# A change to a kernel

A Trainium2 kernel in raw Bass. Each change is traced through the code before it is run; then its result is given, and at the end why.

## The inputs

From the reference program:

~~~python
kernel_name = 'mk_xattn_seq_d4_seqx_r4_3f62eb'
~~~

The reference program's inputs, by name, type and shape:

~~~text
x: float32 [8, 512, 256]
ctx_768: float32 [8, 64, 192]
L0_xattn_Wq1: float32 [256, 1024]
L0_xattn_Wk1: float32 [256, 1024]
L0_xattn_Wv1: float32 [256, 1024]
L0_xattn_Wo1: float32 [1024, 256]
L0_xattn_bo1: float32 [256]
L0_xattn_Wq2: float32 [256, 1024]
L0_xattn_Wk2: float32 [192, 1024]
L0_xattn_Wv2: float32 [192, 1024]
L0_xattn_Wo2: float32 [1024, 256]
L0_xattn_bo2: float32 [256]
L0_xattn_Wp: float32 [256, 2048]
L0_xattn_bp: float32 [2048]
L0_xattn_W2: float32 [1024, 256]
L0_xattn_b2: float32 [256]
L0_xattn_g1: float32 [256]
L0_xattn_be1: float32 [256]
L0_xattn_g2: float32 [256]
L0_xattn_be2: float32 [256]
L0_xattn_g3: float32 [256]
L0_xattn_be3: float32 [256]
L1_xattn_pre_w1: float32 [192, 256]
L1_xattn_pre_w2: float32 [256, 256]
L1_xattn_norm_w: float32 [4, 256]
L1_xattn_in_proj_w: float32 [4, 1024, 256]
L1_xattn_conv_w: float32 [4, 512, 4]
L1_xattn_conv_b: float32 [4, 512]
L1_xattn_x_proj_w: float32 [4, 48, 512]
L1_xattn_dt_proj_w: float32 [4, 512, 16]
L1_xattn_dt_proj_b: float32 [4, 512]
L1_xattn_A_log: float32 [4, 512, 16]
L1_xattn_D_param: float32 [4, 512]
L1_xattn_out_proj_w: float32 [4, 256, 512]
L1_xattn_final_norm_w: float32 [256]
L2_xattn_ln1_w: float32 [256]
L2_xattn_ln1_b: float32 [256]
L2_xattn_ln2_w: float32 [192]
L2_xattn_ln2_b: float32 [192]
L2_xattn_ln3_w: float32 [256]
L2_xattn_ln3_b: float32 [256]
L2_xattn_Wq: float32 [256, 256]
L2_xattn_Wkv: float32 [192, 512]
L2_xattn_Wproj: float32 [256, 256]
L2_xattn_bproj: float32 [256]
L2_xattn_W1: float32 [256, 1024]
L2_xattn_b1: float32 [1024]
L2_xattn_W2: float32 [1024, 256]
L2_xattn_b2: float32 [256]
L3_xattn_Wq: float32 [256, 256]
L3_xattn_bq: float32 [256]
L3_xattn_Wk: float32 [256, 192]
L3_xattn_bk: float32 [256]
L3_xattn_Wv: float32 [256, 192]
L3_xattn_bv: float32 [256]
L3_xattn_Wd: float32 [256, 256]
L3_xattn_bd: float32 [256]
L3_xattn_g_q: float32 [256]
L3_xattn_be_q: float32 [256]
L3_xattn_g_kv: float32 [192]
L3_xattn_be_kv: float32 [192]
~~~

## The kernel

This version passes the check below. Parts that the changes do not touch are left out, as marked.

~~~python
from contextlib import ExitStack
import concourse.bass as bass
from concourse import mybir
F32 = mybir.dt.float32
ALU = mybir.AluOpType
ACT = mybir.ActivationFunctionType
AX = mybir.AxisListType
P = 128
B, T, D, DC = 8, 512, 256, 192
PRE, S1 = 64, 576
KD = D // P
M = 64
# ... lines 13 to 18 stand in the diff
CROWS = (P, DC - P)
VEC_SIZES = [
    ("bo1", 2), ("bo2", 2), ("bp", 16), ("b2_0", 2), ("g1", 2), ("be1", 2), ("g2", 2), ("be2", 2), ("g3", 2), ("be3", 2),
    ("final", 2),
    ("l1w", 2), ("l1b", 2), ("l2w", 2), ("l2b", 2), ("l3w", 2), ("l3b", 2), ("bproj", 2), ("b1", 8), ("b2_2", 2),
    ("bq", 2), ("bk", 2), ("bv", 2), ("bd", 2), ("gq", 2), ("beq", 2), ("gkv", 2), ("bekv", 2),
# ... lines 25 to 31 left out
class Count:
    def __init__(self, n=0):
        self.before, self.n = 0, n
    def __call__(self, ahead=0):
        return self.before + (self.n + ahead)
    def add(self, k=1):
        self.n += k
    def round(self, i, share, start=0):
        self.before, self.n = i * share + start, 0
class Core:
    def __init__(self, nc, ctx, dram):
        self.nc, self.ctx, self.dram = nc, ctx, dram
        sb = lambda name, shape: ctx.enter_context(nc.sbuf_tensor(name, shape, F32))
        self.X = sb("X", [P, KD, B, S1])
        self.C = sb("C", [P, 2, B * M])
        self.vec = sb("vec", [P, NVEC])
        self.ident = sb("ident", [P, P])
        self.mean_d = sb("mean_d", [P, P])
        self.mean_c = sb("mean_c", [P, P])
        self.weights = [sb("weights0", [P, 8192]), sb("weights1", [P, 8192])]
        self.work = sb("work", [P, 25728])
        self.banks = ctx.enter_context(nc.psum_tensor("banks", [P, 8, 512], F32))
        self.lane_v, self.lane_s = self.banks[:, 6, :], self.banks[:, 7, :]
# ... lines 55 to 61 stand in the diff
    def sem(self, name):
        return self.ctx.enter_context(self.nc.semaphore(name))
    def v(self, name, j=0, n=1):
        at = VEC[name][0] + j
        return self.vec[:, at:at + n]
# ... lines 67 to 75 left out
def wview(core, side, at, rows, n):
    return core.weights[side][:, at:at + rows * n].rearrange("p (k n) -> p k n", k=rows)
class Lanes:
    def __init__(self, core, stage):
        self.v_full, self.v_free = core.sem(f"{stage}_v_full"), core.sem(f"{stage}_v_free")
        self.s_full, self.s_free = core.sem(f"{stage}_s_full"), core.sem(f"{stage}_s_free")
class Norm:
    def __init__(self, core, stage):
        self.squared = core.sem(f"{stage}_squared")
        self.rstd = core.sem(f"{stage}_rstd")
        self.scaled = core.sem(f"{stage}_scaled")
        self.ready = core.sem(f"{stage}_normed")
def load_weights(e, core, side, parts):
    for at, src in parts:
        rows, cols = src.shape
        full = rows // P
# ... lines 92 to 100 left out
def norm_mean_pe(e, core, ln, V, x, mean, N):
    e.wait_ge(ln.v_free, V())
    for k, (r, ap) in enumerate(x):
        mm = e.matmul(core.lane_v[:, 0:N], mean[0:r, :], ap, start=(k == 0), stop=(k == len(x) - 1))
    mm.then_inc(ln.v_full, 1)
    V.add()
def norm_variance_pe(e, core, nm, ln, S, n, x, mean, squared, N):
    e.wait_ge(ln.s_free, S())
    e.wait_ge(nm.squared, n + 1)
    for k, (r, _) in enumerate(x):
        mm = e.matmul(core.lane_s[:, 0:N], mean[0:r, :], squared[0:r, k, :], start=(k == 0), stop=(k == len(x) - 1))
    mm.then_inc(ln.s_full, 1)
    S.add()
def norm_centre_dve(e, core, ln, V, x, centred, N):
    e.wait_ge(ln.v_full, V(1))
    for k, (r, ap) in enumerate(x):
        last = e.tensor_tensor(centred[0:r, k, :], ap, core.lane_v[0:r, 0:N], ALU.subtract)
    last.then_inc(ln.v_free, 1)
    V.add()
def norm_scale_dve(e, core, nm, ln, s_done, rows, centred, std, out, g):
    e.wait_ge(ln.s_free, s_done)
    for k, r in enumerate(rows):
        last = e.scalar_tensor_tensor(out=out[0:r, k, :], in0=centred[0:r, k, :], scalar=core.v(g, k)[0:r, :],
                                      in1=std[0:r, :], op0=ALU.mult, op1=ALU.mult)
    last.then_inc(nm.scaled, 1)
def norm_square_act(e, nm, ln, v_done, rows, centred, squared):
    e.wait_ge(ln.v_free, v_done)
    for k, r in enumerate(rows):
        last = e.activation(squared[0:r, k, :], centred[0:r, k, :], ACT.Square)
    last.then_inc(nm.squared, 1)
def norm_root_act(e, core, nm, ln, S, n, std, N):
    lane = core.lane_s[:, 0:N]
    e.wait_ge(ln.s_full, S(1))
    e.activation(lane, lane, ACT.Ln, bias=core.eps[:]).then_inc(nm.rstd, 1)
    e.wait_ge(nm.rstd, n + 1)
    e.activation(std, lane, ACT.Exp, scale=-0.5).then_inc(ln.s_free, 1)
    S.add()
def norm_bias_act(e, core, nm, n, rows, out, be):
    e.wait_ge(nm.scaled, n + 1)
    for k, r in enumerate(rows):
        last = e.activation(out[0:r, k, :], out[0:r, k, :], ACT.Identity, bias=core.v(be, k)[0:r, :])
    last.then_inc(nm.ready, 1)
def norm_pe(e, core, nm, ln, V, S, n, x, mean, squared, N):
    norm_mean_pe(e, core, ln, V, x, mean, N)
    norm_variance_pe(e, core, nm, ln, S, n, x, mean, squared, N)
def norm_dve(e, core, nm, ln, V, S, n, x, centred, std, out, g, N):
    norm_centre_dve(e, core, ln, V, x, centred, N)
    S.add()
    norm_scale_dve(e, core, nm, ln, S(), [r for r, _ in x], centred, std, out, g)
def norm_act(e, core, nm, ln, V, S, n, rows, centred, squared, std, out, be, N):
    V.add()
    norm_square_act(e, nm, ln, V(), rows, centred, squared)
    norm_root_act(e, core, nm, ln, S, n, std, N)
    norm_bias_act(e, core, nm, n, rows, out, be)
def batches(e, body):
    with e.Fori(0, B - 1) as b:
        body(b, True)
    body(B - 1, False)
# ... lines 159 to 165 left out
PAIRS = H0 // 2
def self_attention(core):
    at = 0
    normed, at = core.area(at, KD, T)
    centred, at = core.area(at, KD, T)
    squared, at = core.area(at, KD, T)
    std, at = core.area(at, T)
    q, at = core.area(at, 8, T)
    k_, at = core.area(at, 8, T)
    v_, at = core.area(at, 4, INNER)
    probs, at = core.area(at, 4, 2, T)
    probsT, at = core.area(at, 2, 4, T)
    nmax, at = core.area(at, 4, 2)
    sums, at = core.area(at, 4, 2)
    rsum, at = core.area(at, 4, 2)
    wq, wk, wv, wo = (wview(core, 0, 2048 * j, 2 if j < 3 else 8, INNER if j < 3 else D) for j in range(4))
    ln, nm = Lanes(core, "self"), Norm(core, "self")
    s_full = core.sem("self_scores")
    nmax_ready = core.sem("self_nmax")
    exp_done = core.sem("self_exp")
    rsum_ready = core.sem("self_rsum")
    p_ready = core.sem("self_probs")
    t_full = core.sem("self_t_full")
    tv_free, ts_free = core.sem("self_tv_free"), core.sem("self_ts_free")
    x_in = lambda b: [(P, core.X[:, k, b, PRE:S1]) for k in range(KD)]
    rows = [P] * KD
    MEAN_HEAD, VARIANCE_HEAD = 4, 8
    V_SHARE, S_SHARE = 12 + PAIRS // 2 + 1 + 2, 12 + PAIRS // 2 + 1
    v_done = lambda b: b * V_SHARE + (1 + 12 + MEAN_HEAD // 4 + 1)
    s_done = lambda b: b * S_SHARE + (1 + 12 + VARIANCE_HEAD // 4 + 1)
    with core.nc.Block() as block:
        @block.sync
        def _(e):
            d = core.dram
            load_weights(e, core, 1, [(0, d["L0_xattn_Wq2"]), (2048, d["L0_xattn_Wk2"]), (4096, d["L0_xattn_Wv2"]),
                                      (6144, d["L0_xattn_Wo2"])])
# ... lines 202 to 390 left out
        def _(e):
            with e.Fori(0, B) as b:
                for n in range(H0 * UNITS):
                    slot = n % (2 * UNITS)
                    e.wait_ge(rsum_ready, b * (H0 * UNITS) + (n + 1))
                    e.tensor_tensor(probs[:, slot], probs[:, slot], rsum[:, slot, :].unsqueeze(2).to_broadcast([P, 2, T]), ALU.mult) \
                        .then_inc(p_ready, 1)
def lanes_of(core, ln, V, S):
    return ((core.lane_v, ln.v_free, ln.v_full, V), (core.lane_s, ln.s_free, ln.s_full, S))
def norm_context(core, nth, g, be, out, squared, std):
    ln, nm = core.context_lanes, core.context_norm
# ... lines 402 to 406 left out
        def _(e):
            norm_pe(e, core, nm, ln, *counts(), nth, x, core.mean_c, squared, N)
        @block.vector
        def _(e):
            norm_dve(e, core, nm, ln, *counts(), nth, x, out, std, out, g, N)
        @block.scalar
        def _(e):
            e.preload_act_table_set("natural_log_exp_and_others")
            norm_act(e, core, nm, ln, *counts(), nth, CROWS, out, squared, std, out, be, N)
def cross_attention(core, name, side, weights, heads, width, norm, bias, ctx_norm, prefetch):
# ... lines 417 to 419 left out
    QT = T // P
    at = 0
    normed, at = core.area(at, KD, T)
    centred, at = core.area(at, KD, T)
    squared, at = core.area(at, KD, T)
    std, at = core.area(at, T)
    q, at = core.area(at, tiles, T)
    mixed, at = core.area(at, tiles, T)
    probs, at = core.area(at, QT, heads * M)
    probsT, at = core.area(at, chunks, T)
    kblk, at = core.area(at, tiles, hpt * M)
    vblk, at = core.area(at, chunks, P)
    kmask, at = core.area(at, hpt, M)
    vmask, at = core.area(at, per_tile, P)
    ctx2, at = core.area(at, 2, 2, M)
    rowmax, at = core.area(at, QT, heads)
    rowsum, at = core.area(at, QT, heads)
    if ctx_norm:
        context, at = core.area(at, 2, B * M)
        norm_context(core, 0, ctx_norm[0], ctx_norm[1], context, squared, std)
    else:
        context = core.C
    wq, wk, wv, wo = (wview(core, side, c, r, n) for c, r, n in weights)
    ln, nm = Lanes(core, name), Norm(core, name)
    masks_ready, vmask_ready = core.sem(f"{name}_kmask"), core.sem(f"{name}_vmask")
    ctx_ready = core.sem(f"{name}_ctx_ready")
    s_full = core.sem(f"{name}_scores")
    max_done, shifted = core.sem(f"{name}_max"), core.sem(f"{name}_shifted")
    exp_done = core.sem(f"{name}_exp")
    sum_done, rsum_ready = core.sem(f"{name}_sum"), core.sem(f"{name}_rsum")
    p_ready = core.sem(f"{name}_probs")
    t_full = core.sem(f"{name}_t_full")
    tv_free, ts_free = core.sem(f"{name}_tv_free"), core.sem(f"{name}_ts_free")
    V_GROUPS = inner // 512 if inner > 512 else 1
    v_cols = inner // V_GROUPS
    V_SHARE, S_SHARE = 1 + 1 + V_GROUPS + tiles + 2, 1 + tiles
    BEFORE = 1 + 1 + V_GROUPS
    v_start = lambda b: b * V_SHARE + (BEFORE - KD) if not isinstance(b, int) or b > 0 else BEFORE
    v_done = lambda b: v_start(b) + (tiles // 2 + 1)
    s_done = lambda b: b * S_SHARE + (1 + tiles // 2 + 1)
    v_round = lambda V, b: V.round(b, V_SHARE, BEFORE - KD) if not isinstance(b, int) or b > 0 else V.round(0, V_SHARE, BEFORE)
    rows = [P] * KD
    T_BANK = (4, 0, 2, 4)
    banks = core.banks
    out_bank = lambda m: ((core.lane_v, banks[:, 0, :]), (core.lane_s, banks[:, 1, :]))[m % 2][m // 2 % 2]
    k_bank, v_bank = banks[:, 2, :], (banks[:, 3, :], banks[:, 4, :])
    x_in = lambda b: [(P, core.X[:, k, b, PRE:S1]) for k in range(KD)]
    with core.nc.Block() as block:
        @block.sync
        def _(e):
            prefetch(e)
# ... lines 471 to 479 left out
            def bring_context(b):
                for j in range(2):
                    for k, r in enumerate(CROWS):
                        own = context[0:r, k, bass.ts(b, M)]
                        last = e.tensor_tensor(ctx2[0:r, k, j, :], own, core.one[0:r, 0:1].to_broadcast([r, M]), ALU.mult)
                last.then_inc(ctx_ready, 1)
# ... lines 486 to 607 left out
            def residual(b, m):
                e.wait_ge(ln.v_full, V(1))
                x = core.X[:, m, b, PRE:S1]
                e.scalar_tensor_tensor(out=x, in0=core.lane_v, scalar=core.v(bias, m), in1=x, op0=ALU.add, op1=ALU.add) \
                    .then_inc(ln.v_free, 1)
                V.add()
# ... lines 614 to 688 left out
def feed_forward(core, name, side, w1, w2, norm, b1, b2, gated, prefetch):
    at = 0
    normed, at = core.area(at, KD, T)
    centred, at = core.area(at, KD, T)
    squared, at = core.area(at, KD, T)
    std, at = core.area(at, T)
    hidden, at = core.area(at, 8, T)
    gate, at = core.area(at, 2, T)
    ln, nm = Lanes(core, name), Norm(core, name)
    gelu_done = core.sem(f"{name}_gelu")
    V_SHARE, S_SHARE = (1 + 8 + 2, 1 + 8) if gated else (1 + 4 + 2, 1 + 4)
    x_in = lambda b: [(P, core.X[:, k, b, PRE:S1]) for k in range(KD)]
    if gated:
        groups = [g for m in range(8) for g in ((1, 8 + m), (0, m))]
    else:
        groups = [(m % 2, m) for m in range(8)]
    nth = lambda i: sum(which == groups[i][0] for which, _ in groups[:i])
    bank = lambda i: core.banks[:, 2 * groups[i][0] + nth(i) % 2, :]
    MEAN_AT, VARIANCE_AT = len(groups) // 4, len(groups) // 2
    before = lambda lane, i: sum(which == lane for which, _ in groups[:i])
    v_done = lambda b: b * V_SHARE + (1 + before(0, MEAN_AT) + 1)
    s_done = lambda b: b * S_SHARE + (1 + before(1, VARIANCE_AT) + 1)
    rows = [P] * KD
    with core.nc.Block() as block:
        @block.sync
        def _(e):
            prefetch(e)
        @block.tensor
        def _(e):
# ... lines 718 to 720 left out
            def body(b, more):
                V.round(b, V_SHARE, 1)
                S.round(b, S_SHARE, 1)
                lanes = lanes_of(core, ln, V, S)
                e.wait_ge(nm.ready, b + 1)
                for i, (which, m) in enumerate(groups):
# ... lines 727 to 730 left out
                    _, free, full, c = lanes[which]
# ... lines 732 to 748 left out
        def _(e):
            V, S = Count(), Count()
            norm_dve(e, core, nm, ln, V, S, 0, x_in(0), centred, std, normed, norm[0], T)
            def body(b, more):
# ... lines 753 to 770 left out
                if more:
                    e.wait_ge(ln.s_full, S())
# ... lines 773 to 781 left out
        def _(e):
# ... lines 783 to 785 left out
            def body(b, more):
                V.round(b, V_SHARE, 1)
                S.round(b, S_SHARE, 1)
                for i, (which, m) in enumerate(groups):
# ... lines 790 to 796 left out
                    if which == 1:
                        e.wait_ge(ln.s_full, S(1))
# ... lines 799 to 804 left out
                        e.activation(to, bank(i), ACT.Gelu, bias=core.v(b1, m)).then_inc(ln.s_free, 1)
# ... lines 806 to 814 left out
def feed_forward_0(core):
    d = core.dram
    feed_forward(core, "ff0", 0, wview(core, 0, 0, 2, 2048), wview(core, 0, 4096, 8, D), ("g3", "be3"), "bp", "b2_0", True,
                 lambda e: load_mamba(e, core, 0))
def cross_attention_2(core):
    cross_attention(core, "cross2", 0, [(0, 2, D), (512, 2, D), (1024, 2, D), (1536, 2, D)], 16, 16,
                    ("l1w", "l1b"), "bproj", ("l2w", "l2b"), lambda e: load_last(e, core))
def feed_forward_2(core):
    feed_forward(core, "ff2", 0, wview(core, 0, 2048, 2, HID), wview(core, 0, 4096, 8, D), ("l3w", "l3b"), "b1", "b2_2", False,
                 lambda e: None)
def load_second(e, core):
    d = core.dram
    kv = d["L2_xattn_Wkv"]
    load_weights(e, core, 0, [(0, d["L2_xattn_Wq"]), (512, kv[:, 0:D]), (1024, kv[:, D:2 * D]), (1536, d["L2_xattn_Wproj"]),
                              (2048, d["L2_xattn_W1"]), (4096, d["L2_xattn_W2"])])
def load_last(e, core):
    d = core.dram
# ... lines 832 to 1010 stand in the diff
BODIES = 2 * CHUNKS
UN = 64
PAIRS_N = UN // 2
GROUPS = DI // 64
SP_ = DS // 2
BY_POOL = ((0, 3, 5), (0, 2, 4, 6), (0, 2, 4, 6), (0, 2, 4))
NQ = sum(len(a) for a in BY_POOL)
# ... lines 1018 to 1023 left out
LW = {"norm": (0, 2), "conv_b": (2, 4), "dt_b": (6, 4), "D": (10, 4), "A_log": (14, 64)}
# ... lines 1025 to 1038 left out
def load_first(e, core, layer):
    rows = layer_of(core.dram["conv_rows"], layer)
    e.dma_start(conv_part(core, TAPS - 1), tiled(core.dram["in_w"], layer)[:, :, 0:DI]).then_inc(core.first_loaded, 16)
    for j in range(TAPS - 1):
        e.dma_start(conv_part(core, j)[:, 0, :], rows[j, :].partition_broadcast(P)).then_inc(core.first_loaded, 16)
    e.dma_start(core.weights[1][:, ROW_AT:ROW_AT + DI], rows[TAPS - 1, :].partition_broadcast(P)).then_inc(core.first_loaded, 16)
# ... lines 1045 to 1051 left out
def load_out(e, core, layer):
    e.dma_start(part(core, OUT_AT, KI, D), tiled(core.dram["out_w"], layer)).then_inc(core.out_loaded, 16)
FIRST_LOAD, Z_LOAD, MIDDLE_LOAD, OUT_LOAD = 96, 16, 48, 16
def load_mamba(e, core, _):
    core.first_loaded, core.middle_loaded = core.sem("first_loaded"), core.sem("middle_loaded")
    core.out_loaded, core.z_loaded = core.sem("out_loaded"), core.sem("z_loaded")
# ... lines 1058 to 1061 left out
def prepend(core):
    w1, w2 = wview(core, 0, 6144, 2, D), wview(core, 0, 6656, 2, D)
    hidden, _ = core.area(0, KD, B * M)
    ln = Lanes(core, "pre")
    with core.nc.Block() as block:
        @block.sync
        def _(e):
            load_weights(e, core, 0, [(6144, core.dram["L1_xattn_pre_w1"]), (6656, core.dram["L1_xattn_pre_w2"])])
        @block.tensor
        def _(e):
            e.wait_ge(core.w_loaded[0], core.w_count[0])
            for m in range(KD):
                e.wait_ge(ln.s_free, m)
# ... lines 1075 to 1084 left out
        def _(e):
            for m in range(KD):
                e.wait_ge(ln.s_full, m + 1)
                e.activation(hidden[:, m, :], core.lane_s, ACT.Silu).then_inc(ln.s_free, 1)
        @block.vector
        def _(e):
            for m in range(KD):
                e.wait_ge(ln.v_full, m + 1)
                e.tensor_copy(core.X[:, m, :, 0:PRE], core.lane_v.rearrange("p (b t) -> p b t", b=B)).then_inc(ln.v_free, 1)
# ... lines 1094 to 1096 left out
def table(*names):
    return {name: i for i, name in enumerate(names)}
# ... lines 1099 to 1111 left out
def mamba(core):
    at = 0
    ring, at = core.area(at, RING, 2, TC)
    dt_rep, at = core.area(at, 2, 2, TC)
    u_rep, at = core.area(at, 2, 2, TC)
    x, at = core.area(at, 2, KI, TC)
    z, at = core.area(at, 2, KI, TC)
    dt, at = core.area(at, KI, TC)
    u, at = core.area(at, KI, TC)
    normed, at = core.area(at, 2, KD, TC + TAPS - 1)
    xdbl, at = core.area(at, TC)
    state, at = core.area(at, UN)
    decay, at = core.area(at, UN)
    decay_next, at = core.area(at, UN)
    fold, at = core.area(at, 64)
    zero, at = core.area(at, 1)
    log_1, at = core.area(at, 1)
    far, at = core.area(at, 2)
    tiny, at = core.area(at, 1)
    scrap, at = core.area(at, 24)
# ... lines 1132 to 1138 left out
    banks = core.banks
    ybank = [banks[:, 4, :], banks[:, 5, :]]
    lane_v, lane_s = core.lane_v, core.lane_s
    lanes = (lane_v, lane_s)
    X = core.X.rearrange("p k b t -> p k (b t)")
    chunk = lambda c: X[:, :, (c % CHUNKS) * TC:(c % CHUNKS + 1) * TC]
    scratch = core.nc.dram_tensor("mamba_bc", (2, 2, DS, TC), F32, kind="Internal").ap()
    ln = Lanes(core, "mamba")
    S = lambda name: core.sem(f"mamba_{name}")
# ... lines 1148 to 1150 left out
    squared_ready, rstd, silu = S("squared"), S("rstd"), S("silu")
    bc_stored = S("bc_stored")
    bc_ready = [S(f"bc_ready{a}") for a in range(SP_ // 2)]
    u_done, kept, saved, magnitude, soft = S("u_done"), S("kept"), S("saved"), S("magnitude"), S("soft")
# ... lines 1155 to 1168 left out
    soft_at = lambda N, t, d: val(N, 3 * KI, 3 * KI + 3 * t + d)
# ... lines 1170 to 1296 left out
        ts, tv = ((0, 1), (3, 2))[pair]
# ... lines 1298 to 1306 left out
        at = slice(2 * pair, 2 * pair + 2)
# ... lines 1308 to 1319 left out
        M, (j, t) = (N, in_group[g - 2]) if g >= 2 else (previous(N), in_group[STEP_GROUPS + g - 2])
# ... lines 1321 to 1421 left out
    def residual(e, N, m, c):
        xc = chunk(c + CHUNKS - 1)[:, m, :]
        if m == 0:
            e.wait_ge(ln.s_full, s_at(N, "B0"))
            e.tensor_tensor(xc, xc, lane_s, ALU.add).then_inc(ln.s_free, 1)
        else:
            e.wait_ge(y_full, y_at(N, "B1"))
            e.tensor_tensor(xc, xc, ybank[1], ALU.add).then_inc(y_added, 1)
    def times_c(e, N, n, j, h):
        i = 2 * j + h
        last = e.tensor_tensor(ring_pair(n, j)[:, h, :], banks[:, slot_of(i), :], bc[:, j % SP_, 1, :], ALU.mult)
# ... lines 1433 to 1440 left out
        at = slice(2 * pair, 2 * pair + 2)
# ... lines 1442 to 1730 left out
def final_norm(core):
    squared, _ = core.area(0, 2, KD, T)
    full, logged, rooted = core.sem("final_full"), core.sem("final_logged"), core.sem("final_rooted")
    squared_ready, scaled = core.sem("final_squared"), core.sem("final_scaled")
    lane = lambda b: (core.lane_v, core.lane_s)[b % 2]
    x_in = lambda b: core.X[:, :, b, PRE:S1]
    with core.nc.Block() as block:
        @block.sync
        def _(e):
            load_second(e, core)
        @block.tensor
        def _(e):
            for b in range(B):
                e.wait_ge(squared_ready, b + 1)
                if b >= 2:
                    e.wait_ge(scaled, b - 1)
                for k in range(KD):
                    mm = e.matmul(lane(b), core.mean_d[:], squared[:, b % 2, k, :], start=(k == 0), stop=(k == KD - 1))
                mm.then_inc(full, 1)
        @block.scalar
        def _(e):
            e.preload_act_table_set("natural_log_exp_and_others")
            for b in range(2):
                e.activation(squared[:, b], x_in(b), ACT.Square).then_inc(squared_ready, 1)
            for b in range(B):
                e.wait_ge(full, b + 1)
                e.activation(lane(b), lane(b), ACT.Ln, bias=core.eps[:]).then_inc(logged, 1)
                if b + 2 < B:
                    e.activation(squared[:, b % 2], x_in(b + 2), ACT.Square).then_inc(squared_ready, 1)
                e.wait_ge(logged, b + 1)
                e.activation(lane(b), lane(b), ACT.Exp, scale=-0.5).then_inc(rooted, 1)
        @block.vector
        def _(e):
            for b in range(B):
                e.wait_ge(rooted, b + 1)
                for k in range(KD):
                    x = core.X[:, k, b, PRE:S1]
# ... lines 1768 to 1774 stand in the diff
    with core.nc.Block() as block:
        @block.sync
        def _(e):
            e.dma_start(core.vec[:], d["vec"]).then_inc(core.loaded, 16)
            for k in range(KD):
                e.dma_start(core.X[:, k, :, PRE:S1], d["xT"][k * P:(k + 1) * P]).then_inc(core.loaded, 16)
            load_weights(e, core, 0, [(0, d["L0_xattn_Wq1"]), (2048, d["L0_xattn_Wk1"]), (4096, d["L0_xattn_Wv1"]),
                                      (6144, d["L0_xattn_Wo1"])])
            e.dma_start(core.C[:, 0, :], d["ctxT"][0:P]).then_inc(core.loaded, 16)
            e.dma_start(core.C[0:DC - P, 1, :], d["ctxT"][P:DC]).then_inc(core.loaded, 16)
        @block.gpsimd
        def _(e):
            e.memset(core.mean_d[:], 1.0 / D).then_inc(c_ready, 1)
            e.memset(core.mean_c[:], 1.0 / DC).then_inc(c_ready, 1)
            e.memset(core.eps[:], EPS).then_inc(c_ready, 1)
            e.memset(core.ident[:], 0.0).then_inc(c_ready, 1)
            e.memset(core.one[:], 1.0).then_inc(c_ready, 1)
# ... lines 1792 to 1814 stand in the diff
    def tall(a):
        return np.concatenate([np.asarray(a), np.zeros(2 * P - DC, np.float32)]).reshape(2, P).T
    g = lambda n: np.asarray(i[n])
    def per_layer(a):
        return a.reshape(LAYERS, -1, P, a.shape[-1]).transpose(0, 2, 1, 3).reshape(LAYERS, P, -1)
    layer_parts = {
        "norm": per_layer(g("L1_xattn_norm_w")[..., None]), "conv_b": per_layer(g("L1_xattn_conv_b")[..., None]),
        "dt_b": per_layer(g("L1_xattn_dt_proj_b")[..., None]),
        "D": per_layer(g("L1_xattn_D_param")[..., None]), "A_log": g("L1_xattn_A_log").reshape(LAYERS, GROUPS, 64, SP_, 2).transpose(0, 4, 2, 1, 3).reshape(LAYERS, P, -1),
    }
    parts = {
# ... lines 1826 to 1832 left out
        "b2_2": cols(g("L2_xattn_b2")), "bq": cols(g("L3_xattn_bq")), "bk": cols(g("L3_xattn_bk")),
        "bv": cols(g("L3_xattn_bv")), "bd": cols(g("L3_xattn_bd")), "gq": cols(g("L3_xattn_g_q")),
        "beq": cols(g("L3_xattn_be_q")), "gkv": tall(g("L3_xattn_g_kv")), "bekv": tall(g("L3_xattn_be_kv")),
    }
    a = {
        "xT": g("x").transpose(2, 0, 1), "ctxT": g("ctx_768").transpose(2, 0, 1).reshape(DC, B * M),
        "layer_vec": np.concatenate([layer_parts[n] for n in LW], axis=2),
        "vec": np.concatenate([parts[n] for n, _ in VEC_SIZES], axis=1),
# ... lines 1841 to 1847 stand in the diff
        a[n] = g(n)
    return {n: np.ascontiguousarray(x) for n, x in a.items()}
def kernel(**inputs):
    import concourse.bacc as bacc
    from concourse.bass_utils import run_bass_kernel_spmd
    nc = bacc.Bacc("TRN2", target_bir_lowering=False, num_devices=1)
    arrays = layouts(inputs)
    dram = {n: nc.dram_tensor(f"in_{n}", a.shape, F32, kind="ExternalInput").ap() for n, a in arrays.items()}
    out = nc.dram_tensor("out_T", (D, B, T), F32, kind="ExternalOutput").ap()
# ... lines 1857 to 1859 left out
~~~

## The check

Each version is built for the chip and then run in the instruction-level simulator with its race detector on. The run must end, and the outputs must be finite and agree with the reference within bounds. A version can fail by a data race, a semaphore race, a deadlock, NaN or inf, wrong values, a read of memory that it has not written, or a refusal by the build. The simulator fills memory that was never written with NaN and refuses most reads of bytes that still belong to an earlier tile.

## Change 1, to the kernel above

~~~diff
--- before.py
+++ after.py
@@ -13,6 +13,7 @@
 H0, DH0 = 16, 64
 INNER = H0 * DH0
 HID = 4 * D
+QT = T // P
 LAYERS, DI, DS, DTR, TAPS = 4, 512, 16, 16, 4
 KI = DI // P
 EPS = 1e-5
@@ -55,7 +56,7 @@
         self.eps = sb("eps", [P, 1])
         self.one = sb("one", [P, KI])
         self.const_ready = self.sem("const_ready")
-        self.loaded = self.sem("loaded")
+        self.loaded = self.stored = self.sem("loaded")
         self.w_loaded = [self.sem("w0_loaded"), self.sem("w1_loaded")]
         self.context_lanes, self.context_norm = Lanes(self, "context"), Norm(self, "context")
         self.w_count = [0, 0]
@@ -832,179 +833,272 @@
     load_weights(e, core, 1, [(0, d["L3_Wq"]), (512, d["L3_Wk"]), (1024, d["L3_Wv"]), (1536, d["L3_Wd"])])
 def last_attention(core):
     at = 0
-    normed, at = core.area(at, KD, T)
-    centred, at = core.area(at, KD, T)
-    squared, at = core.area(at, KD, T)
-    std, at = core.area(at, T)
+    centred, at = core.area(at, 4, KD, T)
+    squared, at = core.area(at, 4, KD, T)
+    square_sum, at = core.area(at, 4, T)
     context, at = core.area(at, 2, B * M)
-    q, at = core.area(at, KD, T)
-    kT, at = core.area(at, KD, M)
-    v_, at = core.area(at, D)
-    ctx1, at = core.area(at, 2, M)
-    probs, at = core.area(at, 4, M)
+    ctx_squared, at = core.area(at, 2, B * M)
+    std, at = core.area(at, B * M)
+    kT, at = core.area(at, KD, B * M)
+    vT, at = core.area(at, KD, B * M)
+    kq, at = core.area(at, KD, B * M)
+    kqg, at = core.area(at, KD, B * M)
+    beq_rep, at = core.area(at, KD, P)
+    bq_rep, at = core.area(at, KD, P)
+    offset, at = core.area(at, B // 2, 2 * M)
+    vo, at = core.area(at, B // 2, D)
+    bias, at = core.area(at, KD)
+    rstd, at = core.area(at, 2, 8)
+    probs, at = core.area(at, 2, QT, 2 * M)
     probsT, at = core.area(at, T)
-    mixed, at = core.area(at, KD, T)
-    rowmax, at = core.area(at, 4)
-    rowsum, at = core.area(at, 4)
-    name = "last"
-    norm_context(core, 1, "gkv", "bekv", context, squared, std)
+    rowmax, at = core.area(at, 8)
+    rowsum, at = core.area(at, 8)
     wq, wk, wv, wd = (wview(core, 1, 512 * j, 2, D) for j in range(4))
-    ln, nm = Lanes(core, name), Norm(core, name)
-    ctx_ready = core.sem(f"{name}_ctx_ready")
-    s_full = core.sem(f"{name}_scores")
-    max_done, shifted = core.sem(f"{name}_max"), core.sem(f"{name}_shifted")
-    exp_done = core.sem(f"{name}_exp")
-    sum_done, rsum_ready, p_ready = core.sem(f"{name}_sum"), core.sem(f"{name}_rsum"), core.sem(f"{name}_probs")
-    t_full, t_free = core.sem(f"{name}_t_full"), core.sem(f"{name}_t_free")
-    V_SHARE, S_SHARE = 1 + 2 + 1 + 1 + 2, 1 + 1 + 1
-    x_in = lambda b: [(P, core.X[:, k, b, PRE:S1]) for k in range(KD)]
-    QT = T // P
-    rows = [P] * KD
-    V_BEFORE, S_BEFORE = 3, 1
-    v_done = lambda b: b * V_SHARE + (V_BEFORE + 2)
-    s_done = lambda b: b * S_SHARE + (S_BEFORE + 2)
+    banks = core.banks
+    sem = lambda name: core.sem(f"last_{name}")
+    made, made_dve, made_act = sem("made"), sem("made_dve"), sem("made_act")
+    mean_full, centred_ready, squared_ready, sum_ready = sem("mean_full"), sem("centred"), sem("squared"), sem("square_sum")
+    var_full, logged, rooted = sem("var_full"), sem("logged"), sem("rooted")
+    s_full, soft, exp_done = sem("scores"), sem("soft"), sem("exp")
+    t_full, t_copied, o_full, added = sem("t_full"), sem("t_copied"), sem("o_full"), sem("added")
+    MADE = table("mean", "var", "k0", "k1", "v0", "v1", "q0", "q1", "o0", "o1", "bias", "offset")
+    DVE = table("centred", "scaled", "k0", "v0", "q0", "q1", "o0", "bias", "offset")
+    ACT_ = table("squared", "logged", "std", "normed", "k1", "v1", "q0", "q1", "o1")
+    SOFT = table("scaled", "raised", "max", "shifted", "sum", "rsum", "probs")
+    soft_at = lambda p, name: p * len(SOFT) + SOFT[name] + 1
+    rows = list(enumerate(CROWS))
+    pairs = B // 2
+    o_bank = lambda p, i: banks[:, (4, 5, 3, p % 2)[i], :]
     with core.nc.Block() as block:
+        @block.sync
+        def _(e):
+            for p in range(pairs):
+                e.wait_ge(added, 4 * p + 4)
+                for k in range(KD):
+                    e.dma_start(core.out[k * P:(k + 1) * P, 2 * p:2 * p + 2, :], core.X[:, k, 2 * p:2 * p + 2, PRE:S1]) \
+                        .then_inc(core.stored, 16)
+            e.wait_ge(core.stored, STORED + 16 * KD * pairs)
         @block.gpsimd
         def _(e):
-            def bring_context(b):
-                for k, r in enumerate(CROWS):
-                    own = context[0:r, k, bass.ts(b, M)]
-                    last = e.tensor_tensor(ctx1[0:r, k, :], own, core.one[0:r, 0:1].to_broadcast([r, M]), ALU.mult)
-                last.then_inc(ctx_ready, 1)
-            bring_context(0)
-            with e.Fori(0, B - 1) as b:
-                e.wait_ge(ln.v_free, b * V_SHARE + V_BEFORE)
-                bring_context(b + 1)
+            for b in range(B):
+                e.wait_ge(squared_ready, b + 1)
+                e.tensor_tensor(square_sum[:, b % 4, :], squared[:, b % 4, 0, :], squared[:, b % 4, 1, :], ALU.add).then_inc(sum_ready, 1)
         @block.tensor
         def _(e):
-            V, S = Count(), Count()
+            def means(p):
+                for i in range(2):
+                    b = 2 * p + i
+                    if p > 0:
+                        e.wait_ge(centred_ready, b - 1)
+                    for k in range(KD):
+                        mm = e.matmul(banks[:, 6 + i, :], core.mean_d[:], core.X[:, k, b, PRE:S1], start=(k == 0), stop=(k == KD - 1))
+                    mm.then_inc(mean_full, 1)
+            def scores(p):
+                if p >= 2:
+                    e.wait_ge(added, 4 * (p - 1))
+                for i in range(2):
+                    b = 2 * p + i
+                    e.wait_ge(centred_ready, b + 1)
+                    for t in range(QT):
+                        c = (2 * t + i) * M
+                        for k in range(KD):
+                            mm = e.matmul(banks[:, p % 2, c:c + M], centred[:, b % 4, k, t * P:(t + 1) * P],
+                                          kqg[:, k, b * M:(b + 1) * M], start=(k == 0), stop=(k == KD - 1))
+                    mm.then_inc(s_full, 1)
+                for i in range(2):
+                    b = 2 * p + i
+                    e.wait_ge(sum_ready, b + 1)
+                    for t in range(QT):
+                        c = 8 * (p % 2) + 2 * t + i
+                        mm = e.matmul(banks[:, 2, c:c + 1], square_sum[:, b % 4, t * P:(t + 1) * P], core.mean_d[:, 0:1],
+                                      start=True, stop=True)
+                mm.then_inc(var_full, 1)
+            def turn(p):
+                e.wait_ge(soft, soft_at(p, "probs"))
+                if p > 0:
+                    e.wait_ge(added, 4 * p)
+                for t in range(QT):
+                    mm = e.transpose(banks[:, 3, t * P:(t + 1) * P], probs[:, p % 2, t, :], core.ident[:])
+                mm.then_inc(t_full, 1)
+            def mix(p):
+                e.wait_ge(t_copied, p + 1)
+                for i in range(4):
+                    f, r = i // 2, M * (i % 2)
+                    e.matmul(o_bank(p, i), vo[r:r + M, p, f * P:(f + 1) * P], probsT[r:r + M, :], start=True, stop=True).then_inc(o_full, 1)
             e.wait_ge(core.w_loaded[1], core.w_count[1])
-            norm_pe(e, core, nm, ln, V, S, 0, x_in(0), core.mean_d, squared, T)
-            def project_context(b):
-                e.wait_ge(ctx_ready, b + 1)
-                e.wait_ge(ln.v_free, V())
+            for k, r in rows:
+                mm = e.matmul(banks[:, 0, :], core.mean_c[0:r, :], core.C[0:r, k, :], start=(k == 0), stop=(k == 1))
+            mm.then_inc(made, 1)
+            means(0)
+            e.wait_ge(made_act, ACT_["squared"] + 1)
+            for k, r in rows:
+                mm = e.matmul(banks[:, 1, :], core.mean_c[0:r, :], ctx_squared[0:r, k, :], start=(k == 0), stop=(k == 1))
+            mm.then_inc(made, 1)
+            e.wait_ge(made_act, ACT_["normed"] + 1)
+            for at, w in ((2, wk), (4, wv)):
                 for m in range(KD):
-                    for k, r in enumerate(CROWS):
-                        mm = e.matmul(core.lane_v[:, m * M:(m + 1) * M], wk[0:r, k, m * P:(m + 1) * P], ctx1[0:r, k, :],
-                                      start=(k == 0), stop=(k == 1))
-                mm.then_inc(ln.v_full, 1)
-                V.add()
-                e.wait_ge(ln.v_free, V())
-                for k, r in enumerate(CROWS):
-                    mm = e.matmul(core.lane_v[0:M, 0:D], ctx1[0:r, k, :], wv[0:r, k, :], start=(k == 0), stop=(k == 1))
-                mm.then_inc(ln.v_full, 1)
-                V.add()
-            project_context(0)
-            def body(b, more):
-                V.round(b, V_SHARE, V_BEFORE)
-                S.round(b, S_SHARE, S_BEFORE)
-                lanes = lanes_of(core, ln, V, S)
-                e.wait_ge(nm.ready, b + 1)
-                for m in range(KD):
-                    lane, free, full, c = lanes[m % 2]
-                    e.wait_ge(free, c())
-                    for k in range(KD):
-                        mm = e.matmul(lane, wq[:, k, m * P:(m + 1) * P], normed[:, k, :], start=(k == 0), stop=(k == KD - 1))
-                    mm.then_inc(full, 1)
-                    c.add()
-                e.wait_ge(ln.v_free, V())
-                e.wait_ge(ln.s_free, S())
-                for t in range(QT):
-                    for k in range(KD):
-                        mm = e.matmul(core.banks[:, 0, t * M:(t + 1) * M], q[:, k, t * P:(t + 1) * P], kT[:, k, :],
-                                      start=(k == 0), stop=(k == KD - 1))
-                mm.then_inc(s_full, 1)
-                if more:
-                    norm_mean_pe(e, core, ln, V, x_in(b + 1), core.mean_d, T)
-                    norm_variance_pe(e, core, nm, ln, S, b + 1, x_in(b + 1), core.mean_d, squared, T)
-                e.wait_ge(p_ready, b + 1)
-                for t in range(QT):
-                    mm = e.matmul(core.banks[0:M, 4, t * P:(t + 1) * P], probs[:, t, :], core.ident[:], start=True, stop=True)
-                mm.then_inc(t_full, 1)
-                e.wait_ge(t_free, b + 1)
-                for m in range(KD):
-                    lane, free, full, c = lanes[m % 2]
-                    e.wait_ge(free, c())
-                    e.matmul(lane, v_[0:M, m * P:(m + 1) * P], probsT[0:M, :], start=True, stop=True).then_inc(full, 1)
-                    c.add()
-                if more:
-                    project_context(b + 1)
-                e.wait_ge(ln.v_free, V())
-                e.wait_ge(ln.s_free, S())
-                for m in range(KD):
-                    for k in range(KD):
-                        mm = e.matmul((core.lane_v, core.banks[:, 0, :])[m], wd[:, k, m * P:(m + 1) * P], mixed[:, k, :], start=(k == 0), stop=(k == KD - 1))
-                    mm.then_inc(ln.v_full, 1)
-                    V.add()
-            batches(e, body)
+                    for k, r in rows:
+                        mm = e.matmul(banks[:, at + m, :], w[0:r, k, m * P:(m + 1) * P], context[0:r, k, :], start=(k == 0), stop=(k == 1))
+                    mm.then_inc(made, 1)
+            e.wait_ge(made_dve, DVE["k0"] + 1)
+            e.wait_ge(made_act, ACT_["k1"] + 1)
+            for m in range(KD):
+                for k in range(KD):
+                    mm = e.matmul(banks[:, m, :], wq[:, k, m * P:(m + 1) * P], kT[:, k, :], start=(k == 0), stop=(k == KD - 1))
+                mm.then_inc(made, 1)
+            e.wait_ge(made_dve, DVE["v0"] + 1)
+            e.wait_ge(made_act, ACT_["v1"] + 1)
+            for p in range(pairs):
+                for k in range(KD):
+                    mm = e.matmul(banks[:, 2 + p // 2, p % 2 * D:(p % 2 + 1) * D], vT[:, k, p * P:(p + 1) * P], wd[:, k, :],
+                                  start=(k == 0), stop=(k == KD - 1))
+                if p % 2 == 1:
+                    mm.then_inc(made, 1)
+            for m in range(KD):
+                for k in range(KD):
+                    mm = e.matmul(banks[:, 4, m:m + 1], wd[:, k, m * P:(m + 1) * P], core.v("bv", k), start=(k == 0), stop=(k == KD - 1))
+            mm.then_inc(made, 1)
+            e.wait_ge(made_act, ACT_["q1"] + 1)
+            for k in range(KD):
+                e.matmul(banks[:, 5, :], beq_rep[:, k, :], kq[:, k, :], start=(k == 0), stop=False)
+            for k in range(KD):
+                mm = e.matmul(banks[:, 5, :], bq_rep[:, k, :], kT[:, k, :], start=False, stop=(k == KD - 1))
+            mm.then_inc(made, 1)
+            e.wait_ge(made_dve, DVE["o0"] + 1)
+            e.wait_ge(made_act, ACT_["o1"] + 1)
+            scores(0)
+            for p in range(pairs):
+                if p + 1 < pairs:
+                    means(p + 1)
+                    scores(p + 1)
+                turn(p)
+                mix(p)
         @block.vector
         def _(e):
-            V, S = Count(), Count()
-            norm_dve(e, core, nm, ln, V, S, 0, x_in(0), centred, std, normed, "gq", T)
-            def copy_context():
-                e.wait_ge(ln.v_full, V(1))
-                for m in range(KD):
-                    last = e.tensor_scalar(kT[:, m, :], core.lane_v[:, m * M:(m + 1) * M], core.v("bk", m), None, ALU.add)
-                last.then_inc(ln.v_free, 1)
-                V.add()
-                e.wait_ge(ln.v_full, V(1))
-                e.tensor_copy(v_[0:M, :], core.lane_v[0:M, 0:D]).then_inc(ln.v_free, 1)
-                V.add()
-            copy_context()
-            def body(b, more):
-                V.round(b, V_SHARE, V_BEFORE)
-                e.wait_ge(ln.v_full, V(1))
-                e.tensor_scalar(q[:, 0, :], core.lane_v, core.v("bq", 0), None, ALU.add).then_inc(ln.v_free, 1)
-                V.add()
-                scores = core.banks[:, 0, 0:QT * M].rearrange("p (t m) -> p t m", t=QT)
-                e.wait_ge(s_full, b + 1)
-                e.tensor_reduce(rowmax, scores, AX.X, ALU.max).then_inc(max_done, 1)
-                e.wait_ge(max_done, b + 1)
-                e.tensor_tensor(probs, scores, rowmax.unsqueeze(2).to_broadcast([P, QT, M]), ALU.subtract).then_inc(shifted, 1)
-                if more:
-                    norm_centre_dve(e, core, ln, V, x_in(b + 1), centred, T)
-                e.wait_ge(exp_done, b + 1)
-                e.tensor_reduce(rowsum, probs, AX.X, ALU.add).then_inc(sum_done, 1)
-                e.wait_ge(sum_done, b + 1)
-                e.reciprocal(rowsum, rowsum).then_inc(rsum_ready, 1)
-                e.wait_ge(rsum_ready, b + 1)
-                e.tensor_tensor(probs, probs, rowsum.unsqueeze(2).to_broadcast([P, QT, M]), ALU.mult).then_inc(p_ready, 1)
-                e.wait_ge(t_full, b + 1)
-                e.tensor_copy(probsT[0:M, :], core.banks[0:M, 4, :]).then_inc(t_free, 1)
-                e.wait_ge(ln.v_full, V(1))
-                e.tensor_scalar(mixed[:, 0, :], core.lane_v, core.v("bv", 0), None, ALU.add).then_inc(ln.v_free, 1)
-                V.add()
-                if more:
-                    copy_context()
-                    norm_scale_dve(e, core, nm, ln, s_done(b), rows, centred, std, normed, "gq")
-                for m in range(KD):
-                    e.wait_ge(ln.v_full, V(1))
-                    x = core.X[:, m, b, PRE:S1]
-                    e.scalar_tensor_tensor(out=x, in0=(core.lane_v, core.banks[:, 0, :])[m], scalar=core.v("bd", m), in1=x,
-                                           op0=ALU.add, op1=ALU.add).then_inc(ln.v_free, 1)
-                    V.add()
-            batches(e, body)
+            def centre(b):
+                e.wait_ge(mean_full, b + 1)
+                if b >= 4:
+                    e.wait_ge(s_full, b - 3)
+                e.tensor_tensor(centred[:, b % 4], core.X[:, :, b, PRE:S1], banks[:, 6 + b % 2, :].unsqueeze(1).to_broadcast([P, KD, T]),
+                                ALU.subtract).then_inc(centred_ready, 1)
+            def shift(p):
+                groups = lambda a: a.rearrange("p (g m) -> p g m", m=M)
+                spread = lambda a: a.unsqueeze(2).to_broadcast([P, 8, M])
+                own = probs[:, p % 2].rearrange("p t n -> p (t n)")
+                e.wait_ge(s_full, 2 * p + 2)
+                e.wait_ge(rooted, p + 1)
+                if p >= 2:
+                    e.wait_ge(t_full, p - 1)
+                e.tensor_tensor(groups(own), groups(banks[:, p % 2, :]), spread(rstd[:, p % 2, :]), ALU.mult).then_inc(soft, 1)
+                if p == 0:
+                    e.wait_ge(made_dve, DVE["offset"] + 1)
+                e.wait_ge(soft, soft_at(p, "scaled"))
+                e.tensor_tensor(probs[:, p % 2], probs[:, p % 2], offset[:, p, :].unsqueeze(1).to_broadcast([P, QT, 2 * M]), ALU.add) \
+                    .then_inc(soft, 1)
+                e.wait_ge(soft, soft_at(p, "raised"))
+                e.tensor_reduce(rowmax, groups(own), AX.X, ALU.max).then_inc(soft, 1)
+                e.wait_ge(soft, soft_at(p, "max"))
+                e.tensor_tensor(groups(own), groups(own), spread(rowmax), ALU.subtract).then_inc(soft, 1)
+            def normalise(p):
+                own = probs[:, p % 2].rearrange("p t (g m) -> p (t g) m", m=M)
+                e.wait_ge(exp_done, p + 1)
+                e.tensor_reduce(rowsum, own, AX.X, ALU.add).then_inc(soft, 1)
+                e.wait_ge(soft, soft_at(p, "sum"))
+                e.reciprocal(rowsum, rowsum).then_inc(soft, 1)
+                e.wait_ge(soft, soft_at(p, "rsum"))
+                e.tensor_tensor(own, own, rowsum.unsqueeze(2).to_broadcast([P, 8, M]), ALU.mult).then_inc(soft, 1)
+            def residual(p):
+                for i in range(4):
+                    f, b = i // 2, 2 * p + i % 2
+                    x = core.X[:, f, b, PRE:S1]
+                    e.wait_ge(o_full, 4 * p + i + 1)
+                    e.scalar_tensor_tensor(out=x, in0=o_bank(p, i), scalar=bias[:, f:f + 1], in1=x, op0=ALU.add, op1=ALU.add).then_inc(added, 1)
+            for k in range(KD):
+                ones = core.one[:, 0:1].to_broadcast([P, P])
+                e.tensor_scalar(beq_rep[:, k, :], ones, core.v("beq", k), None, ALU.mult)
+                e.tensor_scalar(bq_rep[:, k, :], ones, core.v("bq", k), None, ALU.mult)
+            e.wait_ge(made, MADE["mean"] + 1)
+            for k, r in rows:
+                last = e.tensor_tensor(context[0:r, k, :], core.C[0:r, k, :], banks[0:r, 0, :], ALU.subtract)
+            last.then_inc(made_dve, 1)
+            centre(0)
+            centre(1)
+            e.wait_ge(made_act, ACT_["std"] + 1)
+            e.wait_ge(made_dve, DVE["centred"] + 1)
+            for k, r in rows:
+                last = e.scalar_tensor_tensor(out=context[0:r, k, :], in0=context[0:r, k, :], scalar=core.v("gkv", k)[0:r, :], in1=std[0:r, :],
+                                              op0=ALU.mult, op1=ALU.mult)
+            last.then_inc(made_dve, 1)
+            e.wait_ge(made, MADE["k0"] + 1)
+            e.tensor_scalar(kT[:, 0, :], banks[:, 2, :], core.v("bk", 0), None, ALU.add).then_inc(made_dve, 1)
+            e.wait_ge(made, MADE["v0"] + 1)
+            e.tensor_copy(vT[:, 0, :], banks[:, 4, :]).then_inc(made_dve, 1)
+            for m in range(KD):
+                e.wait_ge(made_act, ACT_["q0"] + m + 1)
+                e.tensor_scalar(kqg[:, m, :], kq[:, m, :], core.v("gq", m), None, ALU.mult).then_inc(made_dve, 1)
+            e.wait_ge(made, MADE["o0"] + 1)
+            e.tensor_copy(vo[:, 0:2, :], banks[:, 2, :].rearrange("p (a n) -> p a n", a=2)).then_inc(made_dve, 1)
+            e.wait_ge(made, MADE["bias"] + 1)
+            e.tensor_tensor(bias, banks[:, 4, 0:KD], core.v("bd", 0, KD), ALU.add).then_inc(made_dve, 1)
+            e.wait_ge(made, MADE["offset"] + 1)
+            e.tensor_copy(offset, banks[:, 5, :].rearrange("p (a n) -> p a n", a=pairs)).then_inc(made_dve, 1)
+            for p in range(pairs):
+                shift(p)
+                if p + 1 < pairs:
+                    centre(2 * p + 2)
+                    centre(2 * p + 3)
+                normalise(p)
+                residual(p)
         @block.scalar
         def _(e):
-            V, S = Count(), Count()
+            def square(b):
+                e.wait_ge(centred_ready, b + 1)
+                if b >= 4:
+                    e.wait_ge(sum_ready, b - 3)
+                e.activation(squared[:, b % 4], centred[:, b % 4], ACT.Square).then_inc(squared_ready, 1)
+            def root(p):
+                lane = banks[:, 2, 8 * (p % 2):8 * (p % 2) + 8]
+                e.wait_ge(var_full, p + 1)
+                e.activation(lane, lane, ACT.Ln, bias=core.eps[:]).then_inc(logged, 1)
+                e.wait_ge(logged, p + 1)
+                e.activation(rstd[:, p % 2, :], lane, ACT.Exp, scale=-0.5).then_inc(rooted, 1)
             e.preload_act_table_set("natural_log_exp_and_others")
-            norm_act(e, core, nm, ln, V, S, 0, rows, centred, squared, std, normed, "beq", T)
-            def body(b, more):
-                S.round(b, S_SHARE, S_BEFORE)
-                e.wait_ge(ln.s_full, S(1))
-                e.activation(q[:, 1, :], core.lane_s, ACT.Identity, bias=core.v("bq", 1)).then_inc(ln.s_free, 1)
-                S.add()
-                e.wait_ge(shifted, b + 1)
-                e.activation(probs, probs, ACT.Exp).then_inc(exp_done, 1)
-                if more:
-                    norm_square_act(e, nm, ln, v_done(b), rows, centred, squared)
-                    norm_root_act(e, core, nm, ln, S, b + 1, std, T)
-                e.wait_ge(ln.s_full, S(1))
-                e.activation(mixed[:, 1, :], core.lane_s, ACT.Identity, bias=core.v("bv", 1)).then_inc(ln.s_free, 1)
-                S.add()
-                if more:
-                    norm_bias_act(e, core, nm, b + 1, rows, normed, "beq")
-            batches(e, body)
+            e.wait_ge(made_dve, DVE["centred"] + 1)
+            for k, r in rows:
+                last = e.activation(ctx_squared[0:r, k, :], context[0:r, k, :], ACT.Square)
+            last.then_inc(made_act, 1)
+            square(0)
+            e.wait_ge(made, MADE["var"] + 1)
+            e.activation(banks[:, 1, :], banks[:, 1, :], ACT.Ln, bias=core.eps[:]).then_inc(made_act, 1)
+            e.wait_ge(made_act, ACT_["logged"] + 1)
+            e.activation(std, banks[:, 1, :], ACT.Exp, scale=-0.5).then_inc(made_act, 1)
+            square(1)
+            e.wait_ge(made_dve, DVE["scaled"] + 1)
+            for k, r in rows:
+                last = e.activation(context[0:r, k, :], context[0:r, k, :], ACT.Identity, bias=core.v("bekv", k)[0:r, :])
+            last.then_inc(made_act, 1)
+            e.wait_ge(made, MADE["k1"] + 1)
+            e.activation(kT[:, 1, :], banks[:, 3, :], ACT.Identity, bias=core.v("bk", 1)).then_inc(made_act, 1)
+            e.wait_ge(made, MADE["v1"] + 1)
+            e.activation(vT[:, 1, :], banks[:, 5, :], ACT.Copy).then_inc(made_act, 1)
+            for m in range(KD):
+                e.wait_ge(made, MADE["q0"] + m + 1)
+                e.activation(kq[:, m, :], banks[:, m, :], ACT.Copy).then_inc(made_act, 1)
+            e.wait_ge(made, MADE["o1"] + 1)
+            e.activation(vo[:, 2:4, :], banks[:, 3, :].rearrange("p (a n) -> p a n", a=2), ACT.Copy).then_inc(made_act, 1)
+            root(0)
+            for p in range(pairs):
+                own = probs[:, p % 2]
+                e.wait_ge(soft, soft_at(p, "shifted"))
+                e.activation(own, own, ACT.Exp).then_inc(exp_done, 1)
+                if p + 1 < pairs:
+                    square(2 * p + 2)
+                    square(2 * p + 3)
+                    root(p + 1)
+                e.wait_ge(t_full, p + 1)
+                if p > 0:
+                    e.wait_ge(o_full, 4 * p)
+                e.activation(probsT, banks[:, 3, :], ACT.Copy).then_inc(t_copied, 1)
 TC = 512
 CHUNKS = B * S1 // TC
 STEPS = LAYERS * CHUNKS
@@ -1768,7 +1862,7 @@
                     last = e.scalar_tensor_tensor(out=x, in0=x, scalar=core.v("final", k), in1=lane(b), op0=ALU.mult, op1=ALU.mult)
                 last.then_inc(scaled, 1)
 CONSTS = 6
-LOADS = 16 * 5
+LOADS = STORED = 16 * 5
 def start(core):
     d = core.dram
     c_ready = core.const_ready
@@ -1792,23 +1886,15 @@
             e.wait_ge(c_ready, 5)
             e.affine_select(out=core.ident[:], in_=core.ident[:], compare_op=ALU.not_equal, fill=1.0, base=0,
                             pattern=[[-1, P]], channel_multiplier=1).then_inc(c_ready, 1)
-def finish(core, out):
-    stored = core.sem("stored")
-    with core.nc.Block() as block:
-        @block.sync
-        def _(e):
-            for k in range(KD):
-                e.dma_start(out[k * P:(k + 1) * P], core.X[:, k, :, PRE:S1]).then_inc(stored, 16)
-            e.wait_ge(stored, 16 * KD)
 STAGES = [self_attention, cross_attention_0, feed_forward_0, prepend, mamba, final_norm, cross_attention_2, feed_forward_2,
           last_attention]
 def build(nc, dram, out):
     with ExitStack() as ctx:
         core = Core(nc, ctx, dram)
+        core.out = out
         start(core)
         for stage in STAGES:
             stage(core)
-        finish(core, out)
 def layouts(i):
     import numpy as np
     cols = lambda a, w=P: np.asarray(a).reshape(-1, w).T
@@ -1841,7 +1927,7 @@
         "conv_rows": g("L1_xattn_conv_w").reshape(LAYERS, DI, TAPS).transpose(0, 2, 1),
         "in_w": g("L1_xattn_in_proj_w").transpose(0, 2, 1), "x_w": g("L1_xattn_x_proj_w").transpose(0, 2, 1),
         "dt_w": g("L1_xattn_dt_proj_w").transpose(0, 2, 1), "out_w": g("L1_xattn_out_proj_w").transpose(0, 2, 1),
-        "L3_Wq": g("L3_xattn_Wq").T, "L3_Wk": g("L3_xattn_Wk").T, "L3_Wv": g("L3_xattn_Wv").T, "L3_Wd": g("L3_xattn_Wd").T,
+        "L3_Wq": g("L3_xattn_Wq"), "L3_Wk": g("L3_xattn_Wk").T, "L3_Wv": g("L3_xattn_Wv").T, "L3_Wd": g("L3_xattn_Wd").T,
     }
     for n in ["L0_xattn_" + w for w in ("Wq1", "Wk1", "Wv1", "Wo1", "Wq2", "Wk2", "Wv2", "Wo2", "Wp", "W2")] + \
             ["L1_xattn_pre_w1", "L1_xattn_pre_w2"] + ["L2_xattn_" + w for w in ("Wq", "Wkv", "Wproj", "W1", "W2")]:
~~~

### Trace

1. The hunks in order.
   - Module constant `QT = 4`.
   - `core.stored` becomes a second name for `core.loaded`.
   - `last_attention` is rewritten. It gets new work areas, 17 semaphores, four batch pairs, banks 0 to 7, GpSimd sums and per-pair output DMAs.
   - `STORED = LOADS = 80`.
   - `finish` and its semaphore go, and `core.out` is set.
   - `L3_Wq` is no longer transposed.

2. Space in words: centred 4096, squared 4096 and square_sum 2048 reach 10240. context, ctx_squared and std reach 12800. kT, vT, kq and kqg reach 16896. The two reps reach 17408, offset 17920, vo 18944, bias and rstd 18962, probs 19986, probsT 20498, and the rows 20514. `work` holds 25728. Semaphores go from 19 down to 17.

3. Algebra. The old q is Wq·n + bq, with n = centred·rstd·gq + beq. With Wq stored [out, in], `wq[:, k, m*P:(m+1)*P]` against kT contracts over out and gives kq[in, token]. Scores then equal rstd·(centred·gq·kq) + beq·kq + bq·kT. Offset uses `kq` with beq_rep and `kT` with bq_rep, which matches. The old code applied no softmax scale either. The value bias passes through wd once because each probability row sums to 1, and `bias` = wdᵀbv + bd covers it.

4. Column layout. Scores go to c = (2t+i)·64 and the variance to column 8(p%2)+2t+i, so group g = 2t+i agrees with `spread(rstd[:, p % 2, :])`. Offset token columns for pair p are 128p+64i+m, matching `offset[:, p, :]`. The transpose puts (i, m) on partitions. vo rows come from `vT[:, k, p*P:(p+1)*P]`, also (i, m). The batch is 2p+i%2 in both mix and residual. Wrong values find no foothold here.

5. Setup counts. MADE rises mean 1, var 2, k0..v1 3 to 6, q0 7, q1 8, o0 9 (p=1), o1 10 (p=3), bias 11, offset 12. DVE gives centred 1, scaled 2, k0 3, v0 4, q0 5, q1 6, o0 7, bias 8, offset 9. ACT gives squared 1, logged 2, std 3, normed 4, k1 5, v1 6, q0 7, q1 8, o1 9. Every table agrees with issue order.

6. Setup banks. Bank 0 is read for the centred context, then rewritten by q0 after DVE 3. Bank 1 is read by Ln and Exp, then rewritten after ACT 5. Banks 2 and 3 are refilled with vo after DVE 4 and ACT 6. Bank 4 takes the bias after DVE 4, and bank 5 the offset after ACT 8. The in-place context chain is Square, then the scale (waits std, 3), then Identity (waits scaled), then the matmuls (wait normed). The unsignalled beq_rep writes precede later increments on the in-order Vector queue, which PE has waited on. Context rows 64 to 127 of k=1 are never read, since every access takes `[0:r]`.

7. Could the variance matmuls of pair 1 meet Ln/Exp in bank 2? Columns 8 to 15 share the bank with 0 to 7, and the Trainium skill's PSUM page makes any two-engine overlap in one bank and quadrant an error. PE first waits `sum_ready` 3, which needs `squared_ready` 3, so square(2). ACT issues square(2) after root(0), and its queue is strict FIFO. In general sum_ready 2p+3 follows root(p). The start flag clears bits only, so columns 0 to 7 keep their data anyway. No overlap.

8. Bank p%2. scores(2) waits added 4, which is residual(0) having read o_bank(0,3)=bank 0. scores(3) waits added 8, for bank 1. mix(p) writes bank p%2 only after soft "probs", by which time shift(p) has read the scores. Bank 3: turn(p) waits added 4p, and mix i=2 waits t_copied p+1. Banks 4 and 5 in mix(0): t_copied 1 stands behind soft 7, issued after the DVE bias and offset reads. Banks 6 and 7: b=2 waits centred_ready 1, b=3 waits 2, b=7 waits 6.

9. Row tiles in mix. The partition-64 operands contract over rows 64 to 127, and both operands start at 64, which is a legal start. Could two row tiles share a bank while concurrent? The banks for i = 0..3 are 4, 5, 3, p%2, all distinct, so the row-tile collision does not arise.

10. SBUF reuse.
   - centre(4) waits s_full 1. ACT's read of centred slot 0 is covered because shift(1) waited rooted 2, after square(3). For centre(6), rooted 3 covers square(2).
   - square(4) waits sum_ready 1.
   - Does GpSimd at b=4 overwrite square_sum slot 0 while PE reads it? squared_ready 5 needs centred_ready 5, then mean_full 5, issued by means(2) after scores(0). Matmuls complete in program order, so that read has ended.
   - probs slot 0 at p=2 waits t_full 1; p=3 waits t_full 2.
   - probsT at p waits o_full 4p.
   - root(p+1) writes rstd slot (p+1)%2 after soft shifted(p), later than shift(p-1)'s read.

11. Same-engine dependences on Vector. soft_at gives p·7+1 to p·7+7, and waits stand between scale, add, max and subtract, and between sum, reciprocal and multiply. offset is waited at 9, which also covers bias at 8. On ACT both Ln→Exp pairs wait on their own increments.

12. Liveness. At p=0 PE reaches scores(1) and needs centred_ready 3. DVE's shift(0) needs s_full 2 and rooted 1, both available, and then centre(2) and centre(3) run. sum_ready 3 needs ACT square(2) after exp(0), released by soft 4. root(1) then gets var_full 2, normalise(0) releases turn(0), ACT copies, mix runs and residual follows. At p=2, scores(3) waits added 8, given by residual(1), whose mix(1) PE has already issued. At p=3 no next pair is asked for. No cycle forms.

13. Output. `start` makes five DMAs on `loaded`, 80. Each store waits added 4p+4 and adds 16, for eight in all, and the last wait is 80+128=208. That is the full total, so the sharing of one semaphore among DMAs in flight hides nothing. Whether an omitted stage touches `core.loaded` is not printed. Shapes are [128, 2, 512] on both sides.

14. Operand legality. GpSimd touches SBUF only. The DVE multiply, centre and residual each have at most one PSUM tensor. All PSUM writes are fp32 and no output exceeds 512 columns. vo's groups in bank 2 are sequential, so clearing bits loses no open group.

15. Weighing. No fault was found in counts, banks, buffer lifetimes or formulas. The riskiest new access is the variance write into bank 2 beside the in-place Ln. It is closed by `e.wait_ge(sum_ready, b + 1)` together with root(p) preceding square(2p+2) on ACT. The residual risk lies in omitted lines and builder details. The forecast is a pass.

Verdict before the run: it passes the check (chance of passing: 88 in 100).

### Result

The version passed the check. It also gave the right result on a Trainium2 chip.

## Why change 1 passed

A near version failed with a data race:

~~~text
PsumBankConflict: PSUM bank conflict (core 0): Activation READ(banks) and the earlier DVE READ(banks) both use PSUM bank 0, partitions 0-31, and nothing orders them: the earlier instruction is DVE instruction #6074 and engine Activation is only synchronized with DVE instructions through #6072.
[cut]
~~~

From that version to this one:

~~~diff
--- before.py
+++ after.py
@@ -1035,6 +1035,6 @@
             e.tensor_copy(vT[:, 0, :], banks[:, 4, :]).then_inc(made_dve, 1)
             for m in range(KD):
-                e.wait_ge(made, MADE["q0"] + m + 1)
-                e.tensor_scalar(kqg[:, m, :], banks[:, m, :], core.v("gq", m), None, ALU.mult).then_inc(made_dve, 1)
+                e.wait_ge(made_act, ACT_["q0"] + m + 1)
+                e.tensor_scalar(kqg[:, m, :], kq[:, m, :], core.v("gq", m), None, ALU.mult).then_inc(made_dve, 1)
             e.wait_ge(made, MADE["o0"] + 1)
             e.tensor_copy(vo[:, 0:2, :], banks[:, 2, :].rearrange("p (a n) -> p a n", a=2)).then_inc(made_dve, 1)
~~~

The easiest break is bank 0 after PE signals `q0`. Two engines need that product: ACT for `kq` and DVE for `kqg`. This version gives the bank one reader. ACT runs `e.activation(kq[:, m, :], banks[:, m, :], ACT.Copy)`. DVE waits `e.wait_ge(made_act, ACT_["q0"] + m + 1)`, value 7 for m=0 and 8 for m=1, and then reads `kq[:, m, :]` from SBUF.

In the near version DVE waited `made` at `MADE["q0"] + m + 1` and read `banks[:, m, :]`. ACT waits for the same value of `made` before it reads the same bank, so neither read followed the other. The message names an Activation read and an earlier DVE read of PSUM bank 0, with ACT synchronised to DVE only through #6072 and not #6074. It prints no code lines, but the numbers fit the m=0 pair: ACT's wait on `made` reaches DVE only through `k0`, which PE waited for, and DVE issues the `kqg` multiply two instructions after `k0`, as #6074 stands to #6072. Bank 1 has the same shape at m=1; no run shows it.

The deciding rule comes from the message and from the Trainium skill's PSUM page: two engines in one bank and quadrant collide, and two reads count. PE's later write of bank 0 in `scores(0)` is also safe. It waits `DVE["o0"] + 1`, 7, and `ACT_["o1"] + 1`, 9, both after these reads.

The trace in hindsight. The forecast was right. The bank walks of steps 6 to 8 decided it, but the reasons close the real risk only in part. Step 6 lists who reads bank 0 before `q0` and never asks who reads banks 0 and 1 after it; the ACT copy and the `kqg` multiply are not paired anywhere. Step 15 calls the variance write into bank 2 the riskiest access. Its closure recounts: `scores(1)` waits `sum_ready` 3, which needs `square(2)`, issued after `root(0)`. The run raised no conflict there either. Step 13 leaves open whether an omitted stage touches `core.loaded`; the final wait of 208 was met and the outputs were right in the simulator and on a chip. The 17 new semaphores, 20514 words and the tables recount correctly.

To carry over. When a rewrite lets two engines consume one matmul result, list every reader of that PSUM bank after each refill, and check that one reader waits for the other's increment or reads an SBUF copy instead; a shared wait on the matmul does not order two reads.
